# A change to a kernel

A Trainium2 kernel in raw Bass. Each change is traced through the code before it is run; then its result is given, and at the end why.

## The inputs

The reference program's inputs, by name, type and shape:

~~~text
x: float32 [16, 64, 256]
ctx_1024: float32 [16, 1601, 256]
L0_xattn_Wq: float32 [256, 256]
L0_xattn_bq: float32 [256]
L0_xattn_Wk: float32 [256, 256]
L0_xattn_bk: float32 [256]
L0_xattn_Wv: float32 [256, 256]
L0_xattn_bv: float32 [256]
L0_xattn_Wo: float32 [256, 256]
L0_xattn_bo: float32 [256]
L0_xattn_w1: float32 [64, 3]
L0_xattn_b1: float32 [64]
L0_xattn_w2: float32 [64, 64]
L0_xattn_b2: float32 [64]
L0_xattn_w3: float32 [1, 64]
L0_xattn_b3: float32 [1]
L0_attn_ln_g: float32 [256]
L0_attn_ln_b: float32 [256]
L0_attn_mix_w: float32 [256, 1, 3]
L0_attn_mix_b: float32 [256]
L0_attn_Wi: float32 [256, 256]
L0_attn_bi: float32 [256]
L0_attn_Wsin: float32 [256, 64]
L0_attn_bsin: float32 [64]
L0_attn_Wd: float32 [256, 64]
L0_attn_bd: float32 [64]
L0_attn_Wsel: float32 [256, 64]
L0_attn_bsel: float32 [64]
L0_attn_Wso: float32 [64, 256]
L0_attn_bso: float32 [256]
L0_attn_Wg: float32 [256, 256]
L0_attn_bg: float32 [256]
L0_attn_Wout: float32 [256, 256]
L0_attn_bout: float32 [256]
L0_ffn_w_gate: float32 [704, 256]
L0_ffn_w_up: float32 [704, 256]
L0_ffn_w_down: float32 [256, 704]
~~~

## The kernel

This version passes the check below. Parts that the changes do not touch are left out, as marked.

~~~python
from contextlib import ExitStack
import concourse.bass as bass
from concourse import mybir
ALU = mybir.AluOpType
ACT = mybir.ActivationFunctionType
AX = mybir.AxisListType
F32 = mybir.dt.float32
F32R = mybir.dt.float32r
I32 = mybir.dt.int32
P = 128
B = 16
SQ = 64
D = 256
DB = D // P
NTOK = B * SQ
TILES = NTOK // P
H = 16
HD = D // H
SK = 1601
NPAIR = H // 2
PPB = NPAIR // DB
QT4 = H // 4
# ... lines 23 to 28 stand in the diff
S1U = NCH * NPAIR
S2U = KTILES * DB
VU = (KTILES + 1) // 2
DH = 64
SD = 64
FF = 704
FT = (FF + P - 1) // P
FLAST = FF - (FT - 1) * P
FC = FF // 2
# ... lines 38 to 43 stand in the diff
SQ_ACT = [u for u in range(S1U) if u % 4 == 3]
SQ_DVE = [u for u in range(S1U) if u not in SQ_ACT]
# ... lines 46 to 61 stand in the diff
    COL[_n] = sum(w for _, w in COL.values()), _w
NCOL = sum(w for _, w in COL.values())
CST = {"half": (0, 2), "par": (2, 2), "head": (4, QT4 * H)}
NCST = 4 + QT4 * H
QN = 10
WQ_CALLS = 6
# ... lines 68 to 83 stand in the diff
TD = {n: i for i, n in enumerate(TD_STEPS)}
TD_N = len(TD_STEPS)
# ... lines 86 to 88 left out
class Slot:
    def __init__(self, it, r, b=None):
        self.it, self.r, self.b = it, r, b
        self.first = 1 if b is None else 0
        self.par = r % 2
        self.tail = b is None or b >= 3
    def lin(self, k, c=0):
# ... lines 96 to 101 stand in the diff
        return self.tile(TA_N, TA[name] + 1)
    def tl(self, use):
        return self.tile(TL_USES, use + 1)
    def qc(self, call):
# ... lines 106 to 108 left out
    def has(self, lo, hi):
        return self.b is None or lo <= self.b <= hi
    def pj(self, n):
        if self.b is None:
            return self.lin(N_M + N_OLD + N_NEW, N_NEW + N_OLD + N_NEW - (N_M + N_OLD + N_NEW) + n)
        full = N_M + N_OLD + N_NEW
        if self.b == -1:
            return n
        if self.b == 0:
            return N_NEW + n
# ... lines 119 to 124 stand in the diff
            if what[0] == "m":
                ok = self.has(1, B)
            elif what[-1] == 0:
                ok = self.has(0, B - 1)
            else:
                ok = self.has(-1, B - 2)
            if ok:
                got.append((step, self.pj(len(got)), what))
        return got
def need(eng, sem, value):
    if isinstance(value, int) and value <= 0:
        return
    eng.wait_ge(sem, value)
# ... lines 138 to 145 left out
def build(nc, t, q_dram, out):
    ctx = ExitStack()
    with ctx:
        def sb(name, shape, dt=F32):
            return ctx.enter_context(nc.sbuf_tensor(name, shape, dt))
        def ps(name):
            return ctx.enter_context(nc.psum_tensor(name, [P, 512], F32))
        def sem(name):
            return ctx.enter_context(nc.semaphore(name))
        ident = sb("ident", [P, P])
        blockmask = sb("blockmask", [P, TW])
        cst = sb("cst", [P, NCST])
        cols = sb("cols", [P, NCOL])
        rows = sb("rows", [P, 2, D])
        halves = sb("halves", [P, 8])
        wk, wv, wo = (sb(n, [P, DB, D]) for n in ("wk", "wv", "wo"))
# ... lines 162 to 174 left out
        q_hi = sb("q_hi", [P, QT4, SQ], F32R)
        q_lo = sb("q_lo", [P, QT4, SQ], F32R)
        ctxt = sb("ctxt", [P, DB, SK])
        kst = [sb(f"kst{i}", [P, QT4, SK + 1], F32R) for i in range(2)]
        vt = [sb(f"vt{i}", [P, KTILES, D]) for i in range(2)]
        xs = xn = vt[0][:, 0:TILES, :]
        xnt = vt[1][:, 0:TILES, :].rearrange("p a b -> p (a b)").rearrange("p (g n) -> p g n", g=DB)
        qbd = [sb(f"qbd{i}", [P, 2, QT4, TW], F32R) for i in range(2)]
        q2bd = sb("q2bd", [P, 2, QT4, TW], F32R)
# ... lines 184 to 190 stand in the diff
        w1b = acc[:, 0, D:D + 3 * DH].rearrange("p (a b) -> p a b", b=DH)
        idle = sb("idle", [P, 1])
        ksum = sb("ksum", [P, DB, NCH])
        negm = [sb(f"negm{i}", [P, NPAIR, NCH]) for i in range(2)]
# ... lines 195 to 201 stand in the diff
        ksf = sb("ksf", [P, DB])
        hid = sb("hid", [DH, 2, H])
# ... lines 204 to 218 left out
        xn4, outs = xin, h0
        mixt, ut, gt, zt, xqt = (part(DB * P).rearrange("p (a b) -> p a b", b=P) for _ in range(5))
        th = part(FC)
        hb = part(FF)
        hqt = part(FT * P).rearrange("p (a b) -> p a b", b=P)
        qa = sb("qa", [P, 3 * D])
# ... lines 225 to 229 left out
        pvp = ps("pvp")
        pjp = ps("pjp")
        tlp = ps("tlp")
        consts_in = sem("consts_in")
        late_in = sem("late_in")
        xt_in = sem("xt_in")
        ctx_in = [sem(f"ctx_in{i}") for i in range(NCH)]
# ... lines 237 to 243 stand in the diff
        setup_pool = sem("setup_pool")
        setup_pe = sem("setup_pe")
        s1_full, s1_max, s1_exp, s1_sq = (sem(n) for n in ("s1_full", "s1_max", "s1_exp", "s1_sq"))
        qbd_ready = sem("qbd_ready")
        pj_full, pj_free = sem("pj_full"), sem("pj_free")
        ks_ready = sem("ks_ready")
        sc = sem("sc")
        w_ready, c_ready, q2_ready = (sem(n) for n in ("w_ready", "c_ready", "q2_ready"))
        s2_full, s2_exp, pv_done, p_added = (sem(n) for n in ("s2_full", "s2_exp", "pv_done", "p_added"))
        den_done, fin_c = sem("den_done"), sem("fin_c")
        qc = sem("qc")
        tl_full = sem("tl_full")
        wt_full, wt_out = sem("wt_full"), sem("wt_out")
        td = sem("td")
# ... lines 258 to 260 left out
        def col(name, k=0, n=P):
            return cols[0:n, COL[name][0] + k:COL[name][0] + k + 1]
# ... lines 263 to 268 left out
        def _(sp):
# ... lines 270 to 284 left out
            def load_queries(par, start):
                for i in range(2):
                    sp.dma_start(qst[par][HALF * i:HALF * i + HALF, :, :],
                                 q_dram[:, span(start, SQ)].rearrange("(t p) n -> p t n", p=HALF)
                                 ).then_inc(q_in[par], 16)
            load_queries(0, 0)
            for w, n in ((gate_raw, "gate"), (up_raw, "up"), (down_raw, "down"), (wi, "wi"), (wg2, "wg2"),
                         (wout, "wout")):
                sp.dma_start(w[:, :, :], rowblocks(n)).then_inc(late_in, 16)
            sp.dma_start(rows[:, :, :], t["rows"]).then_inc(out_done, 16)
            sp.dma_start(wso[:, :], t["wso"]).then_inc(late_in, 16)
            sp.dma_start(wst[:, :, :, :].rearrange("p a c n -> p (a c) n"), rowblocks("wst")).then_inc(late_in, 16)
            def slot(s):
                if s.tail and s.r == 1:
                    need(sp, wt_out, WT_USES)
                    need(sp, td, s.td(None))
# ... lines 301 to 314 stand in the diff
            run(sp, slot)
            sp.wait_ge(out_done, 16 * TILES + 16)
        @block.tensor
        def _(pe):
            pe.wait_ge(consts_in, 16 * NCONST)
            banks = [s1p[0], s1p[1], s1p[2], s2p[0]]
            for k in range(4):
                g, half = k % 2, k // 2
                pe.wait_ge(setup, SETUP_LN + 4 * (half + 1))
# ... lines 324 to 326 left out
                mm.then_inc(setup_pe, 1)
            for k in range(4):
                g, half = k % 2, k // 2
                pe.wait_ge(setup_act, 4)
                for d in range(DB):
                    mm = nc.tensor.matmul(banks[k][:, :], wq[:, d, P * g:P * g + P],
                                          xnt[:, d, 512 * half:512 * half + 512], start=(d == 0), stop=(d == DB - 1))
                mm.then_inc(setup_pe, 1)
# ... lines 335 to 340 stand in the diff
                        need(pe, sc, s.lin(SC_N, SC_VAR - SC_N))
                        for i in range(2):
                            for f in range(3):
                                mm = nc.tensor.matmul(pjp[0:DH, NPAIR * i:NPAIR * i + NPAIR], w1m[:, f, i, :],
# ... lines 345 to 349 left out
                elif what[0] == "k":
                    _, c, g, off = what
                    lo, w = CH[c]
                    for d in range(DB):
                        mm = nc.tensor.matmul(pjp[:, 0:w], wk[:, d, P * g:P * g + P], ctxt[:, d, lo:lo + w],
# ... lines 355 to 362 stand in the diff
                        for d in range(DB):
                            mm = nc.tensor.matmul(pjp[0:m, D * j:D * j + D], ctxt[:, d, P * k:P * k + m], wv[:, d, :],
                                                  start=(d == 0), stop=(d == DB - 1))
                mm.then_inc(pj_full, 1)
            def scores(s, u):
                c, p = u // NPAIR, u % NPAIR
                t4, j = p // 2, p % 2
# ... lines 370 to 375 stand in the diff
                need(pe, s1_exp, s.lin(S1U, was + 1 - S1U * back))
                w += c == NCH - 1
                for part in range(2):
                    mm = nc.tensor.matmul(s1p[u % 3][:, 0:w], qbd[s.par][:, part, t4, P * j:P * j + P],
                                          kst[s.par][:, t4, lo:lo + w], start=(part == 0), stop=(part == 1))
                mm.then_inc(s1_full, 1)
            def scores2(s, v):
# ... lines 383 to 389 stand in the diff
                                 start=True, stop=False, skip_group_check=True)
                for i in range(2):
                    t4 = 2 * g + i
                    for part in range(2):
                        mm = nc.tensor.matmul(s2p[v % 2][0:m, TW * i:TW * i + TW],
                                              kst[1 - s.par][:, t4, P * k:P * k + m], q2bd[:, part, t4, :],
                                              start=False, stop=(part == 1), skip_group_check=True)
# ... lines 397 to 412 stand in the diff
            def denominators(s):
                need(pe, p_added, s.lin(S2U - DB, -(S2U - DB)))
                for j in range(PPB):
                    for g in range(DB):
                        mm = nc.tensor.matmul(pvp[32 * j:32 * j + 32, 2 * P + P * g:2 * P + P * g + P], ones[:, :],
                                              acc[:, g, P * j:P * j + P], start=False, stop=True,
                                              skip_group_check=True)
                mm.then_inc(den_done, 1)
# ... lines 421 to 442 left out
            def tail(s, pos):
# ... lines 444 to 521 left out
                mm.then_inc(tl_full, 1)
# ... lines 523 to 541 stand in the diff
                        tail(s, step + STEPS * (s.r - 1))
            run(pe, slot)
        @block.scalar
        def _(act):
# ... lines 546 to 557 left out
            def project(s, use, what):
# ... lines 559 to 561 left out
                if what[0] == "m":
                    n = what[1]
                    nc.scalar.activation(hid[:, n, :], pjp[0:DH, 0:H], ACT.Gelu,
                                         bias=col("b1" if n == 0 else "b2", 0, DH)).then_inc(pj_free, 1)
                    return
                _, c, g, off = what
# ... lines 568 to 579 stand in the diff
                need(act, s1_max, s.lin(S1U, u + 1))
                was, back = before(u)
                if was in SQ_DVE:
                    need(act, s1_sq, s.lin(len(SQ_DVE), SQ_DVE.index(was) + 1 - len(SQ_DVE) * back))
                else:
                    need(act, s1_sqa, s.lin(len(SQ_ACT), SQ_ACT.index(was) + 1 - len(SQ_ACT) * back))
                nc.scalar.activation(ering[:, u % 3, 0:w], s1p[u % 3][:, 0:w], ACT.Exp,
                                     bias=negm[s.par][:, p, c:c + 1],
                                     accum_out=s1c[s.par][:, p, c:c + 1]).then_inc(s1_exp, 1)
            def squares(s, u):
                c, p = u // NPAIR, u % NPAIR
                e = ering[:, u % 3, 0:CH[c][1]]
                need(act, s1_exp, s.lin(S1U, u + 1))
                nc.scalar.activation(e, e, ACT.Square, accum_out=s2c[s.par][:, p, c:c + 1]).then_inc(s1_sqa, 1)
            def exp2(s, v):
                k, g = v // DB, v % DB
                m = P if k < KTILES - 1 else KLAST
                need(act, s2_full, s.lin(S2U, v + 1 - S2U))
                if k == 0:
                    need(act, den_done, s.lin(1, -1))
                    dst = acc[:, g, :]
                else:
                    need(act, p_added, s.lin(S2U - DB, v - DB - NPR + 1 - (S2U - DB)))
                    need(act, pv_done, s.lin(S2U, (v - NPR if v - NPR >= DB else v - NPR - DB) + 1 - S2U))
                    dst = pring[0:m, (v - DB) % NPR, :]
                nc.scalar.activation(dst, s2p[v % 2][0:m, :], ACT.Exp).then_inc(s2_exp, 1)
# ... lines 606 to 622 left out
            def tail(s, pos):
# ... lines 624 to 653 left out
                elif pos == T_AT["h_t0"] + 1:
                    need(act, tl_full, s.tl(12))
                    nc.scalar.activation(hqt[:, 0:4, :].rearrange("p a b -> p (a b)"), tlp[:, :],
                                         ACT.Identity).then_inc(ta, 1)
                elif pos == T_AT["h_t1"] + 1:
                    need(act, tl_full, s.tl(13))
                    nc.scalar.activation(hqt[:, 4, :], tlp[:, 0:P], ACT.Identity)
                    nc.scalar.activation(hqt[0:FLAST, 5, :], tlp[0:FLAST, P:2 * P], ACT.Identity).then_inc(ta, 1)
# ... lines 662 to 691 stand in the diff
            nc.gpsimd.memset(powh[:, :], -0.5)
# ... lines 693 to 695 left out
            nc.gpsimd.tensor_tensor(rstd[:, :], mv[:, :, 1], epst[:, :], ALU.add).then_inc(setup_pool, 1)
            pool.wait_ge(setup_pool, 2)
# ... lines 698 to 714 stand in the diff
                        for part, q in enumerate((q_hi, q_lo)):
                            nc.gpsimd.tensor_tensor(
# ... lines 717 to 719 left out
                                .to_broadcast([P, QT4, 4, SQ]), ALU.mult).then_inc(qbd_ready, 1)
# ... lines 721 to 731 left out
        def _(dve):
            class Chain:
                def __init__(self, sem_, base):
                    self.sem, self.base, self.n = sem_, base, 0
                def __call__(self, ins, wait=True):
                    ins.then_inc(self.sem, 1)
                    self.n += 1
                    if wait:
                        dve.wait_ge(self.sem, self.base + self.n)
# ... lines 741 to 762 left out
            for f, k in enumerate((1.0 / (SQ * SK), -1.0 / SQ, 1.0 / SQ)):
                for i in range(2):
# ... lines 765 to 795 stand in the diff
                    v = raw[:, k:k + 3, :].rearrange("p a b -> p (a b)")
                else:
                    v = down_raw[:, call - 4, :]
                quantize(blocks16(v), v.shape[1] // QB, QN * call)
# ... lines 800 to 806 left out
            def maxima(s, u):
                ch, p = u // NPAIR, u % NPAIR
                w = CH[ch][1]
                need(dve, s1_full, s.lin(S1U, u + 1))
                if ch == NCH - 1:
                    nc.vector.tensor_copy(feat[s.par][:, 0, p:p + 1], s1p[u % 3][:, w:w + 1])
                nc.vector.tensor_reduce(negm[s.par][:, p, ch:ch + 1], s1p[u % 3][:, 0:w], AX.X, ALU.max,
                                        negate=True).then_inc(s1_max, 1)
            def squares(s, u):
                ch, p = u // NPAIR, u % NPAIR
                e = ering[:, u % 3, 0:CH[ch][1]]
                need(dve, s1_exp, s.lin(S1U, u + 1))
                nc.vector.tensor_tensor_reduce(e, e, e, 1.0, 0.0, ALU.mult, ALU.add,
                                               s2c[s.par][:, p, ch:ch + 1]).then_inc(s1_sq, 1)
            def statistics(s, part):
                par = 1 - s.par
                f, nm, ss1, ss2 = feat[par], negm[par], s1c[par], s2c[par]
                def wide(x):
                    return x.unsqueeze(2).to_broadcast([P, NPAIR, NCH])
# ... lines 826 to 832 left out
                elif part == 1:
                    c = Chain(sc, s.lin(SC_N, SC_DIFF - SC_N))
                    need(dve, w_ready, s.lin(1, 0))
# ... lines 836 to 843 stand in the diff
                    c(nc.vector.tensor_scalar(f[:, 2, :], r8[:, 4, :], 1.0 / (SK - 1), -1.0 / (SK * (SK - 1)),
# ... lines 845 to 851 stand in the diff
                    need(dve, pj_free, use + 1)
# ... lines 853 to 859 stand in the diff
                    c(nc.vector.tensor_tensor(hm[:, :, :], it_.unsqueeze(1).to_broadcast([P, QT4, H]),
# ... lines 861 to 868 left out
                                                     op0=ALU.mult, op1=ALU.mult), False)
# ... lines 870 to 882 stand in the diff
                            blockmask[:, :].rearrange("p (h q) -> p h q", h=4).unsqueeze(1)
                            .to_broadcast([P, QT4, 4, SQ]), ALU.mult).then_inc(q2_ready, 1)
            def project(s, use, what):
                if what[0] == "v":
# ... lines 887 to 889 left out
                    if w < VU - 1:
                        nc.vector.tensor_copy(dst[:, 2 * w:2 * w + 2, :].rearrange("p a b -> p (a b)"),
                                              pjp[:, :]).then_inc(pj_free, 1)
                    else:
                        nc.vector.tensor_copy(dst[0:KLAST, KTILES - 1, :], pjp[0:KLAST, 0:D]).then_inc(pj_free, 1)
                elif what[0] == "k":
# ... lines 896 to 910 stand in the diff
                        for i in range(2):
                            half = slice(HALF * i, HALF * i + HALF)
                            c(nc.vector.tensor_copy(k[half, i::2, SK], ksf[half, :]), i == 1)
                        for i in range(2):
                            half = slice(HALF * i, HALF * i + HALF)
                            other = slice(HALF * (1 - i), HALF * (1 - i) + HALF)
# ... lines 917 to 923 stand in the diff
                need(dve, den_done, s.lin(1, -1))
                c(nc.vector.tensor_scalar(fin[:, 0, :, :], dn[:, :, 0, :], cst[:, 2:3], None, ALU.mult), False)
                c(nc.vector.tensor_scalar(fin[:, 1, :, :], pv[:, :, 0, :], cst[:, 2:3], None, ALU.mult))
                c(nc.vector.scalar_tensor_tensor(out=fin[:, 0, :, :], in0=dn[:, :, 1, :], scalar=cst[:, 3:4],
                                                 in1=fin[:, 0, :, :], op0=ALU.mult, op1=ALU.add), False)
# ... lines 929 to 939 stand in the diff
                if pos == T_AT["wo"] + 1:
# ... lines 941 to 1012 left out
                elif pos == LN_AT[2] + 1:
                    need(dve, tg, s.tile(6, 6))
# ... lines 1015 to 1021 stand in the diff
                    c = chain(("gate0", "gate1")[k])
                    c(nc.vector.scalar_tensor_tensor(out=hb[:, FC * k:FC * k + FC], in0=th[:, :], scalar=1.0,
                                                     in1=tlp[:, 0:FC], op0=ALU.add, op1=ALU.mult))
                elif pos in (T_AT["up0"] + 1, T_AT["up1"] + 1):
                    k = 0 if pos == T_AT["up0"] + 1 else 1
                    need(dve, tl_full, s.tl(9 + 2 * k))
                    c = chain(("up0", "up1")[k])
# ... lines 1029 to 1061 stand in the diff
    import concourse.bacc as bacc
    from concourse.bass_utils import run_bass_kernel_spmd
# ... lines 1064 to 1075 left out
    def c(a):
        return np.ascontiguousarray(a)
# ... lines 1078 to 1114 left out
~~~

## The check

Each version is built for the chip and then run in the instruction-level simulator with its race detector on. The run must end, and the outputs must be finite and agree with the reference within bounds. A version can fail by a data race, a semaphore race, a deadlock, NaN or inf, wrong values, a read of memory that it has not written, or a refusal by the build. The simulator fills memory that was never written with NaN and refuses most reads of bytes that still belong to an earlier tile.

## Change 1, to the kernel above

~~~diff
--- before.py
+++ after.py
@@ -23,6 +23,7 @@
 TW = 4 * SQ
 CH = [(0, 400), (400, 400), (800, 400), (1200, 401)]
 NCH = len(CH)
+CW = max(w for _, w in CH)
 KTILES = (SK + P - 1) // P
 KLAST = SK - (KTILES - 1) * P
 GW = H // DB * SQ
@@ -38,6 +39,7 @@
 QB = 16
 EPS = 1e-5
 NPR = 3
+NKF = 2
 LOG_T_MAX = 2.302585092994046
 LOG_T_MIN = -LOG_T_MAX
 STEPS = S1U
@@ -46,16 +48,21 @@
 HALF = P // 2
 def before(u):
     return (u - 3, 0) if u >= 3 else ((S1U - 3, S1U - 2, S1U - 1)[(u + 1) % 3], 1)
-PJ_PLAN = [(2, ("m", 0)), (3, ("m", 1)), (4, ("m", 2)),
-           (5, ("k", 3, 0, 0)), (7, ("k", 3, 1, 0)), (9, ("v", VU - 1, 0)),
-           (12, ("v", 0, 1)), (14, ("k", 0, 0, 1)), (16, ("k", 0, 1, 1)), (18, ("v", 1, 1)),
-           (20, ("k", 1, 0, 1)), (22, ("k", 1, 1, 1)), (24, ("v", 2, 1)), (25, ("v", 3, 1)),
-           (27, ("k", 2, 0, 1)), (28, ("v", 4, 1)), (29, ("k", 2, 1, 1)), (31, ("v", 5, 1))]
-N_M, N_OLD, N_NEW = 3, 3, 12
-CTX_AT = {0: 0, 1: 1, 3: 2, 4: 3}
-CH_FREE = [4, 8, 11]
+PJ_PLAN = [(0, ("k", 2, 1, 0)), (2, ("v", 3, 0)), (4, ("m", 0)), (5.5, ("m", 1)), (6, ("m", 2)), (7, ("v", 4, 0)),
+           (9, ("k", 3, 0, 0)), (11, ("k", 3, 1, 0)), (13, ("v", 5, 0)), (15, ("v", 6, 0)),
+           (17, ("v", 0, 1)), (18, ("k", 0, 0, 1)), (20, ("k", 0, 1, 1)), (22, ("v", 1, 1)), (24, ("k", 1, 0, 1)),
+           (26, ("k", 1, 1, 1)), (28, ("v", 2, 1)), (30, ("k", 2, 0, 1))]
+N_M = sum(w[0] == "m" for _, w in PJ_PLAN)
+N_OLD = sum(w[0] != "m" and w[-1] == 0 for _, w in PJ_PLAN)
+N_NEW = len(PJ_PLAN) - N_M - N_OLD
+CTX_FIRST = {("v", 0, 1): 0, ("v", 1, 1): 1, ("k", 2, 0, 1): 2, ("v", 4, 0): 3}
+CTX_LAST = [("v", 1, 1), ("v", 3, 0), ("v", 4, 0), ("v", 6, 0)]
 Q_AT = 14
-S2_AT = 6
+S2_AT = 11
+STATS_AT = [1, 3, 7, 8, 9, 10]
+W_AT, C_AT, GELU_AT = 2, 8, 5
+DEN_AT = 7
+FIN_AT = [10, 11]
 COL = {}
 for _n, _w in [("bq", 2), ("bk", 2), ("bv", 2), ("b1", 1), ("b2", 1), ("b3", 1), ("ln_g", 2), ("ln_b", 2),
                ("mix_w", 6), ("mix_b", 2), ("bi", 2), ("bsin", 1), ("bd", 1), ("bsel", 1), ("bso", 2), ("bg", 2)]:
@@ -68,16 +75,18 @@
 WT_USES = 9
 TL_USES = 15
 NCONST, NLATE = 12, 8
-SC_DIFF, SC_VAR, SC_CLIP, SC_Q2S, SC_N = 2, 11, 12, 17, 21
+SC_DIFF, SC_VAR, SC_CLIP, SC_Q2S, SC_N = 2, 11, 12, 17, 20
 KS_N = 5
 FIN_PV, FIN_N = 4, 7
 SETUP_HALVES = 6
 SETUP_MV = SETUP_LN = SETUP_HALVES + 2 * TILES
 WQ_SLOT = {0: {2: 0, 8: 1, 14: 2, 20: 3}, 1: {10: 4, 16: 5}}
 W_SLOT = {1: {8: 0, 11: 1, 14: 2, 17: 3, 20: 4, 23: 5}, 2: {8: 6, 11: 7, 14: 8}}
-T_AT = {"wo": 5, "h_t": 13, "state": 17, "u": 18, "g": 19, "y": 22, "out": 25, "x_t": 32, "gate0": 34, "up0": 37,
-        "gate1": 39, "up1": 42, "h_t0": 52, "h_t1": 54, "down": 56}
-LN_AT = [7, 10, 27]
+T_AT = {"wo": 12, "h_t": 18, "state": 21, "u": 23, "g": 25, "y": 27, "out": 29, "x_t": 36, "gate0": 38, "up0": 41,
+        "gate1": 43, "up1": 46, "h_t0": 54, "h_t1": 56, "down": 58}
+LN_AT = [14, 16, 31]
+QUANT_AT = {LN_AT[2] + 1: (0, range(0, 5)), LN_AT[2] + 2: (0, range(5, 10)),
+            **{T_AT["up1"] + 2 + i: (1, range(2 * i, 2 * i + 2)) for i in range(5)}}
 TD_STEPS = ["x1a", "x1", "bn2", "ag2", "xin", "bn3", "base", "ag3", "h0", "c1g0", "c1g1", "c2g0", "c2g1", "c3g0",
             "c3g1", "dec", "dec2", "drive", "selh", "zero", "scan", "ss", "gg", "y0", "y1", "zm", "zt", "x2a", "x2",
             "bn4", "ag4", "xn4", "gate0", "up0", "gate1", "up1", "outs"]
@@ -96,6 +105,12 @@
         return self.it * (2 * k) + (2 * k * self.first + k * self.r + c)
     def tile(self, k, c=0):
         return self.it * k + (c - k + k * self.first)
+    def prev(self):
+        if self.b is None:
+            return Slot(self.it, self.r - 1)
+        return Slot((self.b - 2) // 2, 1 + (self.b - 2) % 2, self.b - 1)
+    def unit(self, step, lag):
+        return (self, step - lag) if step >= lag else (self.prev(), STEPS + step - lag)
     def td(self, name):
         return self.tile(TD_N, 1 if name is None else TD[name] + 2)
     def ta(self, name):
@@ -119,6 +134,8 @@
         if self.b <= B - 1:
             return N_NEW + N_OLD + N_NEW + full * (self.b - 1) + n
         return N_NEW + N_OLD + N_NEW + full * (B - 2) + N_M + N_OLD + n
+    def after(self, what):
+        return next(use + 1 for _, use, w in self.plan() if w == what)
     def plan(self):
         got = []
         for step, what in PJ_PLAN:
@@ -184,7 +201,8 @@
         shift = sb("shift", [P, NPAIR, P], F32R)
         ones_r = sb("ones_r", [P, P], F32R)
         ones = sb("ones", [P, 32])
-        ering = sb("ering", [P, 3, 402])
+        ering = sb("ering", [P, 3, CW])
+        kf = sb("kf", [P, NKF, CW])
         pring = sb("pring", [P, NPR, GW])
         acc = sb("acc", [P, DB, GW])
         wq = acc[:, :, 0:D]
@@ -195,7 +213,7 @@
         s1c = [sb(f"s1c{i}", [P, NPAIR, NCH]) for i in range(2)]
         s2c = [sb(f"s2c{i}", [P, NPAIR, NCH]) for i in range(2)]
         feat = [sb(f"feat{i}", [P, 3, NPAIR]) for i in range(2)]
-        st = sb("st", [P, 5, NPAIR, NCH])
+        st = sb("st", [P, 4, NPAIR, NCH])
         r8 = sb("r8", [P, 5, NPAIR])
         hm = sb("hm", [P, QT4, H])
         q2s = sb("q2s", [P, QT4, SQ])
@@ -237,7 +255,7 @@
         q_out = sem("q_out")
         q_in = [sem(f"q_in{i}") for i in range(2)]
         q_split = sem("q_split")
-        k_hi = sem("k_hi")
+        k_in, k_hi, k_lo = (sem(n) for n in ("k_in", "k_hi", "k_lo"))
         s1_sqa = sem("s1_sqa")
         setup = sem("setup")
         setup_act = sem("setup_act")
@@ -301,14 +319,14 @@
                     sp.dma_start(xt[:, :], t["x"][span(s.tile(P), P), :]).then_inc(xt_in, 16)
                 if s.has(0, B - 2):
                     for c, (lo, w) in enumerate(CH):
-                        need(sp, pj_full, s.pj(CH_FREE[c] - N_NEW if c < NCH - 1 else
-                                               N_OLD + (N_M if s.has(1, B) else 0)))
+                        if c == NCH - 1:
+                            if s.has(1, B):
+                                need(sp, sc, s.lin(SC_N, SC_Q2S - SC_N))
+                            load_queries(1 - s.par, s.lin(SQ, SQ))
+                        need(sp, pj_full, (s.prev() if c == 0 else s).after(CTX_LAST[c]))
                         sp.dma_start(ctxt[:, :, lo:lo + w],
                                      t["ctx"][span(s.lin(1, 1), 1), :, lo:lo + w]
                                      .rearrange("a (c p) k -> p (a c) k", p=P)).then_inc(ctx_in[c], 16)
-                    if s.has(1, B):
-                        need(sp, sc, s.lin(SC_N, SC_Q2S - SC_N))
-                    load_queries(1 - s.par, s.lin(SQ, SQ))
                 if s.tail and s.r == 2:
                     need(sp, td, s.td("outs"))
                     sp.dma_start(out[span(s.tile(P), P), :], outs[:, :]).then_inc(out_done, 16)
@@ -335,6 +353,8 @@
             pe.wait_ge(setup_act, 8)
             def project(s, use, what):
                 need(pe, pj_free, use)
+                if what in CTX_FIRST:
+                    need(pe, ctx_in[CTX_FIRST[what]], s.lin(16, 16 * (what[-1] + 1)))
                 if what[0] == "m":
                     n = what[1]
                     if n == 0:
@@ -355,8 +375,6 @@
                                               start=(d == 0), stop=(d == DB - 1))
                 else:
                     _, w, off = what
-                    if w in CTX_AT:
-                        need(pe, ctx_in[CTX_AT[w]], s.lin(16, 32))
                     for j in range(min(2, KTILES - 2 * w)):
                         k = 2 * w + j
                         m = P if k < KTILES - 1 else KLAST
@@ -370,6 +388,10 @@
                 lo, w = CH[c]
                 if u == 0:
                     need(pe, qbd_ready, s.lin(2, 2))
+                if p in (0, NPAIR // DB):
+                    n = 2 * c + (p > 0)
+                    need(pe, k_hi, s.lin(2 * NCH, n + 1))
+                    need(pe, k_lo, s.lin(4 * NCH, 2 * (n + 1)))
                 if u == (NCH - 1) * NPAIR:
                     need(pe, ks_ready, s.lin(KS_N, KS_N))
                 was, back = before(u)
@@ -383,7 +405,7 @@
                 k, g = v // DB, v % DB
                 m = P if k < KTILES - 1 else KLAST
                 if v == 0:
-                    need(pe, q2_ready, s.lin(2, 0))
+                    need(pe, q2_ready, s.lin(3, 0))
                 need(pe, s2_exp, s.lin(S2U, v - 1 - S2U))
                 nc.tensor.matmul(s2p[v % 2][0:m, :], ones_r[:, 0:m],
                                  shift[:, PPB * g:PPB * g + PPB, :].rearrange("p a b -> p (a b)"),
@@ -397,16 +419,16 @@
                 mm.then_inc(s2_full, 1)
             def probs(g, k):
                 return acc[:, g, :] if k == 0 else pring[:, (DB * k + g - DB) % NPR, :]
-            def values(s, v, back):
+            def values(s, v):
                 k, g = v // DB, v % DB
                 m = P if k < KTILES - 1 else KLAST
-                par = (s.par + back) % 2
                 if v == 0:
                     need(pe, fin_c, s.lin(FIN_N, FIN_PV - 2 * FIN_N))
-                need(pe, s2_exp, s.lin(S2U, v + 1 - back * S2U))
+                need(pe, s2_exp, s.lin(S2U, v + 1 - S2U))
                 for j in range(PPB):
                     p = PPB * g + j
-                    mm = nc.tensor.matmul(pvp[32 * j:32 * j + 32, P * g:P * g + P], vt[par][0:m, k, 32 * p:32 * p + 32],
+                    mm = nc.tensor.matmul(pvp[32 * j:32 * j + 32, P * g:P * g + P],
+                                          vt[1 - s.par][0:m, k, 32 * p:32 * p + 32],
                                           probs(g, k)[0:m, P * j:P * j + P], start=(k == 0 and g == 0),
                                           stop=(k == KTILES - 1), skip_group_check=True)
                 mm.then_inc(pv_done, 1)
@@ -523,19 +545,20 @@
             def slot(s):
                 plan = {step: (use, what) for step, use, what in s.plan()}
                 for step in range(STEPS):
-                    if step == 0 and s.has(2, B + 1):
-                        values(s, S2U - 1, 2)
-                    if step == 2 and s.has(2, B + 1):
+                    if step - 0.5 in plan:
+                        project(s, *plan[step - 0.5])
+                    if s.has(0, B - 1):
+                        scores(s, step)
+                    s_, v = s.unit(step, S2_AT)
+                    if s_.has(1, B) and v < S2U:
+                        scores2(s_, v)
+                    s_, v = s.unit(step, S2_AT + 2)
+                    if s_.has(1, B) and v < S2U:
+                        values(s_, v)
+                    if step == DEN_AT and s.has(2, B + 1):
                         denominators(s)
                     if step in plan:
                         project(s, *plan[step])
-                    if s.has(0, B - 1):
-                        scores(s, step)
-                    v = step - S2_AT
-                    if s.has(1, B) and 0 <= v < S2U:
-                        scores2(s, v)
-                    if s.has(1, B) and 1 <= v <= S2U - 1:
-                        values(s, v - 1, 1)
                     if s.b in W_SLOT and step in W_SLOT[s.b]:
                         weights(W_SLOT[s.b][step])
                     if s.tail:
@@ -568,12 +591,10 @@
                 lo, w = CH[c]
                 if c == 0 and g == 0:
                     need(act, ks_ready, s.lin(KS_N, KS_N))
-                for i in range(2):
-                    half = slice(HALF * i, HALF * i + HALF)
-                    mm = nc.scalar.activation(kst[(s.par + off) % 2][half, 2 * g + i, lo:lo + w], pjp[half, 0:w],
-                                              ACT.Identity, bias=cols[half, COL["bk"][0] + g:COL["bk"][0] + g + 1],
-                                              accum_out=ksum[half, g, c:c + 1])
-                mm.then_inc(k_hi, 1)
+                n = 2 * NCH * off + 2 * c + g
+                need(act, k_lo, s.lin(4 * NCH, 2 * (n + 1 - NKF)))
+                nc.scalar.activation(kf[:, n % NKF, 0:w], pjp[:, 0:w], ACT.Identity, bias=col("bk", g),
+                                     accum_out=ksum[:, g, c:c + 1]).then_inc(pj_free, 1)
             def exp1(s, u):
                 c, p = u // NPAIR, u % NPAIR
                 w = CH[c][1]
@@ -662,30 +683,33 @@
             def slot(s):
                 plan = {step: (use, what) for step, use, what in s.plan()}
                 for step in range(STEPS):
-                    if s.has(1, B) and step == 0:
+                    if s.has(1, B) and step == W_AT:
                         need(act, sc, s.lin(SC_N, SC_DIFF - SC_N))
                         nc.scalar.activation(st[:, 1, :, :], st[:, 0, :, :], ACT.Exp).then_inc(w_ready, 1)
-                    if step in plan and plan[step][1][0] != "m":
-                        project(s, *plan[step])
-                    if step == 2 and s.has(1, B):
-                        project(s, *plan[2])
-                        project(s, *plan[3])
-                    if step == 4 and s.has(1, B):
+                    if s.has(1, B) and step == GELU_AT + 1:
+                        project(s, *plan[GELU_AT + 0.5])
+                    if s.has(1, B) and step == C_AT:
                         need(act, sc, s.lin(SC_N, SC_CLIP - SC_N))
                         nc.scalar.activation(lt[:, 2, :], lt[:, 1, :], ACT.Exp, scale=-1.0).then_inc(c_ready, 1)
-                    if s.has(0, B - 1):
-                        exp1(s, step)
-                        if step - 1 in SQ_ACT:
-                            squares(s, step - 1)
-                    v = step - S2_AT
-                    if s.has(1, B) and 0 <= v < S2U:
-                        exp2(s, v)
-                    if s.b in W_SLOT and step in W_SLOT[s.b]:
-                        weights(W_SLOT[s.b][step])
+                    s_, u = s.unit(step, 1)
+                    if s_.has(0, B - 1):
+                        exp1(s_, u)
+                    s_, u = s.unit(step, 2)
+                    if s_.has(0, B - 1) and u in SQ_ACT:
+                        squares(s_, u)
+                    s_, at = s.unit(step, 1)
+                    uses = {step_: (use, what) for step_, use, what in s_.plan() if what[0] == "k"}
+                    if at in uses:
+                        project(s_, *uses[at])
+                    s_, v = s.unit(step, S2_AT + 1)
+                    if s_.has(1, B) and v < S2U:
+                        exp2(s_, v)
+                    if s.b in W_SLOT and step - 1 in W_SLOT[s.b]:
+                        weights(W_SLOT[s.b][step - 1])
                     if s.tail:
                         tail(s, step + STEPS * (s.r - 1))
-                if s.has(0, B - 1) and STEPS - 1 in SQ_ACT:
-                    squares(s, STEPS - 1)
+                    if s.has(1, B) and step == GELU_AT:
+                        project(s, *plan[GELU_AT - 1])
             run(act, slot)
         @block.gpsimd
         def _(pool):
@@ -698,17 +722,38 @@
             nc.gpsimd.tensor_tensor(rstd[:, :], rstd[:, :], powh[:, :], ALU.pow).then_inc(setup_pool, 1)
             def slot(s):
                 for step in range(STEPS):
-                    v = step - S2_AT
-                    if s.has(1, B) and DB <= v < S2U:
+                    s_, v = s.unit(step, S2_AT + 2)
+                    if s_.has(1, B) and DB <= v < S2U:
                         k, g = v // DB, v % DB
                         m = P if k < KTILES - 1 else KLAST
-                        need(pool, s2_exp, s.lin(S2U, v + 1 - S2U))
+                        need(pool, s2_exp, s_.lin(S2U, v + 1 - S2U))
                         if k == 1:
-                            need(pool, pv_done, s.lin(S2U, v - 1 - S2U))
+                            need(pool, pv_done, s_.lin(S2U, v - 1 - S2U))
                         else:
-                            need(pool, p_added, s.lin(S2U - DB, v - 3 - (S2U - DB)))
+                            need(pool, p_added, s_.lin(S2U - DB, v - 3 - (S2U - DB)))
                         a = acc[0:m, g, :]
                         nc.gpsimd.tensor_tensor(a, a, pring[0:m, (v - DB) % NPR, :], ALU.add).then_inc(p_added, 1)
+                    s_, at = s.unit(step, 2)
+                    for at_, use, what in s_.plan():
+                        if at_ == at and what[0] == "k":
+                            _, ch, g, off = what
+                            lo, w = CH[ch]
+                            n = 2 * NCH * off + 2 * ch + g
+                            k = kst[(s_.par + off) % 2]
+                            need(pool, k_hi, s_.lin(2 * NCH, n + 1))
+                            need(pool, qbd_ready, s.lin(2, 2 + 2 * (step > Q_AT)) if s.has(0, B - 2) else 2)
+                            if s.has(1, B):
+                                added = min(max(step - S2_AT - 2, 0) + 1 - DB, S2U - DB) if step >= S2_AT + 4 else 0
+                                if step < S2_AT + 4 and STEPS + step - S2_AT - 2 < S2U:
+                                    added = STEPS + step - S2_AT - 2 + 1 - DB - (S2U - DB)
+                                need(pool, p_added, s.lin(S2U - DB, added - (S2U - DB)))
+                            for i in range(2):
+                                half = slice(HALF * i, HALF * i + HALF)
+                                other = slice(HALF * (1 - i), HALF * (1 - i) + HALF)
+                                nc.gpsimd.tensor_tensor(k[other, 2 * g + i, lo:lo + w], kf[half, n % NKF, 0:w],
+                                                        k[half, 2 * g + i, lo:lo + w].bitcast(F32),
+                                                        ALU.subtract).then_inc(k_lo, 1)
+                                need(pool, k_lo, s_.lin(4 * NCH, 2 * n + i + 1))
                     if step == Q_AT and s.has(-1, B - 2):
                         need(pool, s1_full, s.lin(S1U, 0))
                         need(pool, q_split, s.lin(2, 4))
@@ -765,31 +810,45 @@
                     c(nc.vector.tensor_scalar(w1m[:, f, i, :], w1b[:, f, :], cst[:, i:i + 1], k, ALU.mult, ALU.mult),
                       False)
             dve.wait_ge(setup, c.n)
-            def quantize(v, nb, idx):
-                q = Chain(qc, idx)
+            def quantize(v, nb, idx, ops=range(QN)):
                 n = nb * QB
                 a = qa[:, 0:n].rearrange("p (a b) -> p a b", b=QB)
                 m = qm[:, 0:n]
                 am, scale, inv = (qs[:, i, 0:nb] for i in range(3))
                 def wide(x):
                     return x.unsqueeze(2).to_broadcast([P, nb, QB])
-                q(nc.vector.tensor_reduce(am, v, AX.X, ALU.max, apply_absolute_value=True))
-                q(nc.vector.tensor_scalar(scale, am, 1.0 / 6.0, 1e-12, ALU.mult, ALU.max))
-                q(nc.vector.reciprocal(inv, scale))
-                q(nc.vector.tensor_scalar(inv, inv, 1.0 - 2.0 ** -22, None, ALU.mult))
-                q(nc.vector.tensor_tensor(a, v, wide(inv), ALU.mult))
-                q(nc.vector.tensor_scalar(m.bitcast(I32), qa[:, 0:n].bitcast(I32), 0x7F800000, None,
-                                          ALU.bitwise_and))
-                q(nc.vector.tensor_scalar(m, m, 1.0, 1.5 * 2.0 ** 22, ALU.max, ALU.mult))
-                q(nc.vector.tensor_tensor(qa[:, 0:n], qa[:, 0:n], m, ALU.add))
-                q(nc.vector.tensor_tensor(qa[:, 0:n], qa[:, 0:n], m, ALU.subtract))
-                q(nc.vector.tensor_tensor(v, a, wide(scale), ALU.mult))
-                assert q.n == QN
+                for op in ops:
+                    if op > 0:
+                        dve.wait_ge(qc, idx + op)
+                    if op == 0:
+                        ins = nc.vector.tensor_reduce(am, v, AX.X, ALU.max, apply_absolute_value=True)
+                    elif op == 1:
+                        ins = nc.vector.tensor_scalar(scale, am, 1.0 / 6.0, 1e-12, ALU.mult, ALU.max)
+                    elif op == 2:
+                        ins = nc.vector.reciprocal(inv, scale)
+                    elif op == 3:
+                        ins = nc.vector.tensor_scalar(inv, inv, 1.0 - 2.0 ** -22, None, ALU.mult)
+                    elif op == 4:
+                        ins = nc.vector.tensor_tensor(a, v, wide(inv), ALU.mult)
+                    elif op == 5:
+                        ins = nc.vector.tensor_scalar(m.bitcast(I32), qa[:, 0:n].bitcast(I32), 0x7F800000, None,
+                                                      ALU.bitwise_and)
+                    elif op == 6:
+                        ins = nc.vector.tensor_scalar(m, m, 1.0, 1.5 * 2.0 ** 22, ALU.max, ALU.mult)
+                    elif op == 7:
+                        ins = nc.vector.tensor_tensor(qa[:, 0:n], qa[:, 0:n], m, ALU.add)
+                    elif op == 8:
+                        ins = nc.vector.tensor_tensor(qa[:, 0:n], qa[:, 0:n], m, ALU.subtract)
+                    else:
+                        ins = nc.vector.tensor_tensor(v, a, wide(scale), ALU.mult)
+                    ins.then_inc(qc, 1)
             def blocks16(v):
                 return v.rearrange("p (a b) -> p a b", b=QB)
             def weights(call):
                 if call == 0:
                     dve.wait_ge(late_in, 16 * NLATE)
+                else:
+                    dve.wait_ge(qc, QN * call)
                 if call < 4:
                     raw = (gate_raw, up_raw)[call // 2]
                     k = 3 * (call % 2)
@@ -836,8 +895,8 @@
                     c(nc.vector.tensor_tensor(st[:, 2, :, :], st[:, 1, :, :], ss1[:, :, :], ALU.mult), False)
                     c(nc.vector.tensor_tensor(st[:, 3, :, :], st[:, 1, :, :], st[:, 1, :, :], ALU.mult))
                     c(nc.vector.tensor_reduce(r8[:, 0, :], st[:, 2, :, :], AX.X, ALU.add), False)
-                    c(nc.vector.tensor_tensor(st[:, 4, :, :], st[:, 3, :, :], ss2[:, :, :], ALU.mult))
-                    c(nc.vector.tensor_reduce(r8[:, 1, :], st[:, 4, :, :], AX.X, ALU.add), False)
+                    c(nc.vector.tensor_tensor(st[:, 3, :, :], st[:, 3, :, :], ss2[:, :, :], ALU.mult))
+                    c(nc.vector.tensor_reduce(r8[:, 1, :], st[:, 3, :, :], AX.X, ALU.add), False)
                     c(nc.vector.reciprocal(r8[:, 2, :], r8[:, 0, :]))
                     c(nc.vector.tensor_tensor(r8[:, 3, :], r8[:, 2, :], r8[:, 2, :], ALU.mult))
                     c(nc.vector.tensor_tensor(r8[:, 4, :], r8[:, 1, :], r8[:, 3, :], ALU.mult))
@@ -845,7 +904,7 @@
                                               ALU.mult, ALU.add), False)
                     assert SC_DIFF + c.n == SC_VAR
                 elif part == 2:
-                    use = s.pj(2)
+                    use = s.after(("m", 2)) - 1
                     need(dve, pj_full, use + 1)
                     nc.vector.tensor_scalar(lt[:, 0, :], pjp[:, 0:H], col("b3"), LOG_T_MAX, ALU.add,
                                             ALU.min).then_inc(pj_free, 1)
@@ -853,7 +912,7 @@
                     c = Chain(sc, s.lin(SC_N, SC_VAR - SC_N))
                     c(nc.vector.tensor_scalar(lt[:, 1, :], lt[:, 0, :], LOG_T_MIN, None, ALU.max), False)
                     assert SC_VAR + c.n == SC_CLIP
-                else:
+                elif part == 3:
                     c = Chain(sc, s.lin(SC_N, SC_CLIP - SC_N))
                     need(dve, c_ready, s.lin(1, 0))
                     it_ = lt[:, 2, :]
@@ -870,13 +929,17 @@
                     assert SC_CLIP + c.n == SC_Q2S
                     c(nc.vector.scalar_tensor_tensor(out=r8[:, 2, :], in0=f[:, 1, :], scalar=2.0, in1=r8[:, 1, :],
                                                      op0=ALU.mult, op1=ALU.mult))
-                    c(nc.vector.tensor_copy(q_hi[:, :, :], q2s[:, :, :]), False)
-                    c(nc.vector.tensor_tensor(shift[:, :, :], ident[:, :].unsqueeze(1).to_broadcast([P, NPAIR, P]),
-                                              r8[:, 2, :].unsqueeze(2).to_broadcast([P, NPAIR, P]), ALU.mult))
+                    c(nc.vector.tensor_copy(q_hi[:, :, :], q2s[:, :, :]))
                     c(nc.vector.tensor_tensor(q_lo[:, :, :], q2s[:, :, :], q_hi[:, :, :].bitcast(F32),
                                               ALU.subtract))
                     assert SC_CLIP + c.n == SC_N
-                    for part, q in enumerate((q_hi, q_lo)):
+                else:
+                    part -= 4
+                    if part == 0:
+                        nc.vector.tensor_tensor(shift[:, :, :], ident[:, :].unsqueeze(1).to_broadcast([P, NPAIR, P]),
+                                                r8[:, 2, :].unsqueeze(2).to_broadcast([P, NPAIR, P]),
+                                                ALU.mult).then_inc(q2_ready, 1)
+                    for q in ((q_hi, q_lo)[part],):
                         nc.vector.tensor_tensor(
                             q2bd[:, part, :, :].rearrange("p t (h q) -> p t h q", h=4),
                             q[:, :, :].bitcast(F32).unsqueeze(2).to_broadcast([P, QT4, 4, SQ]),
@@ -896,15 +959,12 @@
                     _, ch, g, off = what
                     lo, w = CH[ch]
                     k = kst[(s.par + off) % 2]
-                    need(dve, k_hi, s.lin(2 * NCH, 2 * NCH * off + 2 * ch + g + 1))
+                    n = 2 * NCH * off + 2 * ch + g
+                    need(dve, pj_free, use + 1)
                     for i in range(2):
                         half = slice(HALF * i, HALF * i + HALF)
-                        other = slice(HALF * (1 - i), HALF * (1 - i) + HALF)
-                        last = nc.vector.scalar_tensor_tensor(
-                            out=k[other, 2 * g + i, lo:lo + w], in0=pjp[half, 0:w],
-                            scalar=cols[half, COL["bk"][0] + g:COL["bk"][0] + g + 1],
-                            in1=k[half, 2 * g + i, lo:lo + w].bitcast(F32), op0=ALU.add, op1=ALU.subtract)
-                    last.then_inc(pj_free, 1)
+                        last = nc.vector.tensor_copy(k[half, 2 * g + i, lo:lo + w], kf[half, n % NKF, 0:w])
+                    last.then_inc(k_hi, 1)
                     if (ch, g) == (NCH - 1, 1):
                         c = Chain(ks_ready, s.lin(KS_N, 0))
                         c(nc.vector.tensor_reduce(ksf[:, :], ksum[:, :, :], AX.X, ALU.add))
@@ -917,7 +977,9 @@
                             c(nc.vector.tensor_tensor(k[other, i::2, SK], ksf[half, :],
                                                       k[half, i::2, SK].bitcast(F32), ALU.subtract), False)
                         assert c.n == KS_N
-            def finish(s):
+            def finish(s, part):
+                if part == 1:
+                    return divide(s)
                 c = Chain(fin_c, s.lin(FIN_N, -2 * FIN_N))
                 pv = pvp[:, 0:2 * P].rearrange("p (g i q) -> p g i q", g=DB, i=2)
                 dn = pvp[:, 2 * P:4 * P].rearrange("p (g i q) -> p g i q", g=DB, i=2)
@@ -929,11 +991,13 @@
                 c(nc.vector.scalar_tensor_tensor(out=fin[:, 1, :, :], in0=pv[:, :, 1, :], scalar=cst[:, 3:4],
                                                  in1=fin[:, 1, :, :], op0=ALU.mult, op1=ALU.add))
                 assert c.n == FIN_PV
+            def divide(s):
+                c = Chain(fin_c, s.lin(FIN_N, FIN_PV - 2 * FIN_N))
                 c(nc.vector.reciprocal(fin[:, 0, :, :], fin[:, 0, :, :]))
                 c(nc.vector.tensor_tensor(fin[:, 1, :, :], fin[:, 1, :, :], fin[:, 0, :, :], ALU.mult))
                 bv = cols[:, COL["bv"][0]:COL["bv"][0] + DB].unsqueeze(2).to_broadcast([P, DB, SQ])
                 c(nc.vector.tensor_tensor(attnt[:, :, SQ * s.par:SQ * s.par + SQ], fin[:, 1, :, :], bv, ALU.add), False)
-                assert c.n == FIN_N
+                assert FIN_PV + c.n == FIN_N
             def tail(s, pos):
                 def chain(first):
                     return Chain(td, s.tile(TD_N, TD[first] + 1))
@@ -1015,7 +1079,6 @@
                     need(dve, td, s.td("ag4"))
                     c = chain("xn4")
                     c(nc.vector.tensor_scalar(xn4[:, :], x2[:, :], mv[:, 2, 0:1], rstd[:, 2:3], ALU.subtract, ALU.mult))
-                    quantize(blocks16(xn4[:, :]), D // QB, s.tile(2 * QN, QN * WQ_CALLS))
                 elif pos in (T_AT["gate0"] + 2, T_AT["gate1"] + 2):
                     k = 0 if pos == T_AT["gate0"] + 2 else 1
                     need(dve, ta, s.ta(("th0", "th1")[k]))
@@ -1029,33 +1092,41 @@
                     h_ = hb[:, FC * k:FC * k + FC]
                     c(nc.vector.scalar_tensor_tensor(out=h_, in0=h_, scalar=0.5, in1=tlp[:, 0:FC], op0=ALU.mult,
                                                      op1=ALU.mult))
-                    if k == 1:
-                        quantize(blocks16(hb[:, :]), FF // QB, s.tile(2 * QN, QN * (WQ_CALLS + 1)))
                 elif pos == T_AT["down"] + 1:
                     need(dve, tl_full, s.tl(14))
                     c = chain("outs")
                     c(nc.vector.tensor_tensor(outs[:, :], tlp[:, 0:D], x2[:, :], ALU.add), False)
+                if pos in QUANT_AT:
+                    call, ops = QUANT_AT[pos]
+                    v = (xn4, hb)[call]
+                    if ops[0] == 0:
+                        need(dve, td, s.td(("xn4", "up1")[call]))
+                    quantize(blocks16(v[:, :]), v.shape[1] // QB, s.tile(2 * QN, QN * (WQ_CALLS + call)), ops)
             def slot(s):
-                plan = {step: (use, what) for step, use, what in s.plan()}
                 for step in range(STEPS):
-                    if s.has(1, B) and step in (0, 1, 4, 5):
-                        statistics(s, (0, 1, 4, 5).index(step))
-                    if step == 3 and s.has(2, B + 1):
-                        finish(s)
-                    if step in plan:
-                        project(s, *plan[step])
+                    s_, at = s.unit(step, 1)
+                    for at_, use, what in s_.plan():
+                        if at_ == at and what[0] == "v":
+                            project(s_, use, what)
+                    if s.has(0, B - 1):
+                        maxima(s, step)
+                    s_, u = s.unit(step, 2)
+                    if s_.has(0, B - 1) and u in SQ_DVE:
+                        squares(s_, u)
+                    s_, at = s.unit(step, 2)
+                    for at_, use, what in s_.plan():
+                        if at_ == at and what[0] == "k":
+                            project(s_, use, what)
+                    if s.has(1, B) and step in STATS_AT:
+                        statistics(s, STATS_AT.index(step))
+                    if s.has(2, B + 1) and step in FIN_AT:
+                        finish(s, FIN_AT.index(step))
                     if step == Q_AT and s.has(-1, B - 2):
                         split_queries(s)
-                    if s.has(0, B - 1):
-                        maxima(s, step)
-                        if step - 1 in SQ_DVE:
-                            squares(s, step - 1)
                     if s.b in WQ_SLOT and step in WQ_SLOT[s.b]:
                         weights(WQ_SLOT[s.b][step])
                     if s.tail:
                         tail(s, step + STEPS * (s.r - 1))
-                if s.has(0, B - 1) and STEPS - 1 in SQ_DVE:
-                    squares(s, STEPS - 1)
             run(dve, slot)
 def kernel(**inputs):
     import numpy as np
~~~

### Trace

1. Hunks in order.
   - Constants: CW=401, NKF=2, a new PJ_PLAN, CTX_FIRST/LAST, S2_AT 6→11, STATS_AT, DEN_AT, FIN_AT, SC_N 21→20, T_AT, LN_AT, QUANT_AT.
   - Slot: `prev`, `unit`, `after`.
   - Buffers: `ering` narrower, `kf` added (3208 B), `st` 5→4 planes. Semaphores: `k_in`, `k_lo`.
   - SP: context chunks and query load reordered.
   - PE: ctx_in, k_hi/k_lo and q2_ready waits, `values` and `denominators` moved.
   - ACT: K goes from pjp to `kf`; work lags by one step.
   - Pool: adds lag 13; it computes the low K parts.
   - DVE: `quantize` split, statistics in six parts, `finish` in two, high K copies.

2. Slot arithmetic. For a numbered slot, `lin(k,c)` = k·b+c. `prev()` gives it=(b-2)//2, r=1+(b-2)%2, which is slot b-1. In the loop, `Slot(it, 0)` gives 2k·it+2k, batch 2 on the first trip (b=3). For b=-1, `prev()` is b=-2, where every `has` is false and `plan()` is empty. The plan holds 3 m, 7 old and 8 new entries, 18 in all, and `pj` counts from these names. `after` is asked only where its entry exists.

3. Context reload. Chunk 0 (0–399) is read by k0, v0 and v1; its reload waits for `("v", 1, 1)` of the previous slot, after all of them. Chunk 1 ends with v3, chunk 2 with v4 (1024–1279), chunk 3 with v6. CTX_FIRST: v1 is first into 400, k2 g0 first into 800, v4 first into 1200. `s.lin(16, 16 * (what[-1] + 1))` counts batch b+off. Only one load per semaphore is in flight, since the reload waits on later projections. Could SP stall the queries? They follow v4 (step 7) and SC_Q2S (step 8), before the split at step 14. No stall follows.

4. Is K overwritten while scores2 still reads it? New K goes to kst[1-par], which scores2 reads at v=step-11. k0 g0 at step 18 is issued after v=7; tiles 0–3 end at v=6 for g0. k1 g0 at 24 comes after v=13, needing 12. k2 g0 at 30 comes after v=19, needing 18. k2 g1 at next step 0 comes after v=21, needing 19. k3 at 9 comes after v=25 at step 4. Matmuls complete in program order, as the Trainium skill's TensorE page states; pj_full then orders ACT, pj_free the DVE, k_hi the Pool.

5. New K as an input. `need(pe, k_hi, s.lin(2 * NCH, n + 1))` and `need(pe, k_lo, s.lin(4 * NCH, 2 * (n + 1)))` stand at p=0 and p=4 of each chunk; counts per batch are 8 and 16. Column SK is guarded by ks_ready at u=24. `kf` slot n%2 is reused after `2 * (n + 1 - NKF)` low increments; Pool had waited for k_hi, so the DVE reads are finished too. At n=8 this is 14, through n=6.

6. Pool's new operands: both inputs start on one half, the output on the other. All are SBUF, so the PSUM ban does not apply. The Trainium skill warns that consecutive Pool instructions do not order the Q7 cores. Does one low K operation read bytes from an earlier Pool operation? No: kf comes from ACT and k[half] from DVE. It also waits for qbd_ready, p_added and its own k_lo. At step 0 `added` is -6, giving 24(b-1)-6, matching 18 adds done; at step 6 it is 0; at step 15, 1. In slot 15 the weaker `else 2` follows the full wait in slot 14 (steps 20 on). Whether the builder restricts a partition-shifted GpSimd output the Trainium skill does not say.

7. V. vt[1-par] tiles 0–1 end at values v=3; v0 projects at step 17 after values(4). v1 at 22 follows 9, needing 7; v2 at 28 follows 15, needing 11; v3 at next step 2 follows 21, needing 15. Before values(0) at step 13, PE has waited pj_free beyond v6. In slot 16, with no K or V projection, m0 supplies that wait at step 4.

8. Softmax ring. `before(u)` maps 0,1,2 to 30,31,29, matching mod 3. exp1 runs at u+1, squares at u+2, and exp1(u) needs squares(u-3) from step u-1. PE step t needs exp1(t-3) from ACT t-2 and exp2(t-13) from ACT t-1; neither ACT step needs PE t. pring and acc: last add v=25 at Pool step 6, denominators at 7, exp2 into acc at 12 after den_done, values(0) at 13 after FIN_PV from step 10. No cycle appears.

9. Statistics. Part 0 at step 1, ACT weights at 2, part 1 at 3. Are s1c and s2c complete? exp1(31) runs at ACT step 0 and square 31 at step 1, both before `w_ready`; ACT is FIFO. Square 30 is DVE's own at step 0. Then m0 on PE at 4, Gelu ending ACT step 5, m1 opening PE step 6, Gelu opening ACT step 6, m2 ending PE step 6, part 2 at DVE 7. `plan[GELU_AT + 0.5]` and `plan[GELU_AT - 1]` exist for b=1..16. Part 3 ends at 17+3=20=SC_N.

10. shift/q2bd rewritten at steps 9–10: are old scores2 reads over? Part 2's pj_full for m2 follows scores2(25) on PE. Three q2_ready increments match `s.lin(3, 0)`. q_hi is rewritten only after s1_full of u=0, which needed qbd_ready.

11. Finish and tail. FIN_PV=4 splits 4+3; `divide` starts from that waited value. QUANT_AT is 32, 33 and 48–52: ops 0–9 each run once. xn4 is made at 32 and waited by `td`; x_t is 36. hb is complete at 47, h_t0 at 54. Removing the last wait inside `quantize` leaves `dve.wait_ge(qc, QN * call)` for weight calls. LN gaps shrink (14, 16) and y→out is 2; lines 941 to 1012 are left out, so a collision of positions there cannot be decided.

12. Memory: growth is 3208-12-128=3068 B per partition; the total cannot be formed. `ering` and `kf` take at most 401 columns. st plane 3 multiplied in place is read only by the reduction after its wait. kf is written by ACT over all 128 partitions before any read.

13. Weighing: no printed line gives a fault. The riskiest new access is Pool's low write into kst[1-par] during scores2; it closes through program order on PE, pj_full, pj_free and `need(pool, k_hi, ...)`. Unseen tail positions and the shifted Pool output remain as residue. The forecast is a pass.

Verdict before the run: it passes the check (chance of passing: 75 in 100).

### Result

The version passed the check.

## Why change 1 passed

A near version failed with a data race:

~~~text
RaceCondition: Serialization hazard (Pool instruction with Q7 core 4 writing SBUF partitions 64-79 then Pool instruction with Q7 core 0 writing SBUF partitions 64-79): the earlier instruction is Pool instruction #11 and engine Pool is only synchronized with Pool instructions through #9 when the current instruction issues; two Q7 cores both reading, or both writing, the same 16 SBUF partitions at the same time can corrupt data and hang the Pool engine (seen on trn2 hardware). Make the Pool engine wait for the earlier instruction's completion before it issues the current one.
Earlier instruction:
[cut]
~~~

From that version to this one (the hunks that bear on the fault; 2 others are left out):

~~~diff
--- before.py
+++ after.py
@@ -742,11 +742,17 @@
                             k = kst[(s_.par + off) % 2]
                             need(pool, k_hi, s_.lin(2 * NCH, n + 1))
+                            need(pool, qbd_ready, s.lin(2, 2 + 2 * (step > Q_AT)) if s.has(0, B - 2) else 2)
+                            if s.has(1, B):
+                                added = min(max(step - S2_AT - 2, 0) + 1 - DB, S2U - DB) if step >= S2_AT + 4 else 0
+                                if step < S2_AT + 4 and STEPS + step - S2_AT - 2 < S2U:
+                                    added = STEPS + step - S2_AT - 2 + 1 - DB - (S2U - DB)
+                                need(pool, p_added, s.lin(S2U - DB, added - (S2U - DB)))
                             for i in range(2):
                                 half = slice(HALF * i, HALF * i + HALF)
                                 other = slice(HALF * (1 - i), HALF * (1 - i) + HALF)
-                                last = nc.gpsimd.tensor_tensor(k[other, 2 * g + i, lo:lo + w], kf[half, n % NKF, 0:w],
-                                                               k[half, 2 * g + i, lo:lo + w].bitcast(F32),
-                                                               ALU.subtract)
-                            last.then_inc(k_lo, 1)
+                                nc.gpsimd.tensor_tensor(k[other, 2 * g + i, lo:lo + w], kf[half, n % NKF, 0:w],
+                                                        k[half, 2 * g + i, lo:lo + w].bitcast(F32),
+                                                        ALU.subtract).then_inc(k_lo, 1)
+                                need(pool, k_lo, s_.lin(4 * NCH, 2 * n + i + 1))
                     if step == Q_AT and s.has(-1, B - 2):
                         need(pool, s1_full, s.lin(S1U, 0))
~~~

The easiest place to break is the new Pool work on partition halves. Each low-K `tensor_tensor` writes `k[other, ...]`; with `other` = 64–127, its core 0 writes partitions 64–79, because cores are counted from the operand's start. A 128-partition Pool instruction writes those same partitions with core 4. The deciding rule comes from the message: two Q7 cores must not both write (or both read) the same 16 partitions at once, so Pool must wait for the earlier instruction's completion. The Trainium skill adds that consecutive Pool instructions are no barrier between cores.

The near version has no such wait. The message reports core 4, then core 0, on 64–79, with instruction #11 beyond the synchronized #9. #11 is likely the second `qbd` product: the two products at `Q_AT` = 14 come before slot -1's first low-K work at step 20, and that slot has no adds.

The passing version closes that with `need(pool, qbd_ready, ...)`, worth 2 in slot -1. `need(pool, p_added, ...)` does the same for the 128-partition adds. `.then_inc(k_lo, 1)` on each half, followed by `need(pool, k_lo, s_.lin(4 * NCH, 2 * n + i + 1))`, completes each half before any later Pool work. Dropping these waits singly was not run.

The trace in hindsight. The forecast was right, though the decisive risk was only partly reasoned. Step 6 cited the Q7 warning and listed `qbd_ready`, `p_added` and `k_lo`, and its counts recount: -6 at step 0, 0 at step 6, 1 at step 15. It asked only whether low-K reads earlier Pool output; it never asked which cores write partitions 64–79 in neighbouring instructions, the hazard the near version hit. Step 13 ranked the overwrite of `kst` during scores2 highest instead. One detail of step 8 is too general: at u=0 and u=1, `before` makes PE wait for exp1(30) and exp1(31), which ACT runs at its step t-1, not t-2; its conclusion of no cycle stands, since that ACT step does not need PE step t either. The pass settles, for the simulator, the doubts about the shifted Pool output and the tail positions that step 11 left open behind unprinted lines; it settles nothing about the chip.

To carry over. When Pool instructions on a partition half are mixed with 128-partition ones, map each operand's cores from its own start partition, and check for a completion wait wherever two different cores write, or read, the same 16 partitions.
